# Rescheduling of the fused decoder-layer kernel: DMA pacing of the stacked q/k loads, PE/ACT/DVE order in self-attention, Pool dispatch, and weight loads around the expert phase

A Trainium2 kernel in raw Bass, reviewed for correctness before it was run.

## The reference

~~~python
import numpy as np
import jax
import jax.numpy as jnp
def _softmax(x, axis=-1):
    return jax.nn.softmax(x, axis=axis)
def _gelu(x):
    return jax.nn.gelu(x, approximate=True)
def _silu(x):
    return jax.nn.silu(x)
def _sigmoid(x):
    return jax.nn.sigmoid(x)
def _layernorm(x, axis=-1, eps=1e-05):
    m = jnp.mean(x, axis=axis, keepdims=True)
    v = jnp.var(x, axis=axis, keepdims=True)
    return (x - m) / jnp.sqrt(v + eps)
def _scatter_add(tgt, idx, src, axis=0):
    return tgt.at[idx].add(src)
def _segment_sum(src, seg, n):
    return jax.ops.segment_sum(src, seg, n)
kernel_name = 'mk_decoder_preln_d1_seqx_r4_dd1555'
def setup_inputs(seed: int=0):
    np.random.seed(seed)
    _w = jnp.asarray
    def _rec_inputs():
        import jax
        import jax.numpy as jnp
        _rk = jax.random.key(seed)
        x = -0.0002928 + 1 * jax.random.normal(jax.random.fold_in(_rk, 1), (16, 256, 256), jnp.float32)
        _lenS = 256 - jax.random.randint(jax.random.fold_in(_rk, 7), (16,), 0, max(1, 256 // 4) + 1, jnp.int32)
        _lenS2 = 120 - jax.random.randint(jax.random.fold_in(_rk, 8), (16,), 0, max(1, 120 // 4) + 1, jnp.int32)
        _ctx_1024P = jax.random.normal(jax.random.fold_in(_rk, 11), (16, 16, 256), jnp.float32)
        _ctx_1024c = jax.random.dirichlet(jax.random.fold_in(_rk, 511), 0.3 * jnp.ones((16,), jnp.float32), (16, 120))
        _ctx_1024t = jnp.einsum('bsk,bkd->bsd', _ctx_1024c, _ctx_1024P)
        _ctx_1024t = _ctx_1024t * jax.lax.rsqrt(jnp.mean(jnp.square(_ctx_1024t)) + 1e-12) * 0.953939
        ctx_1024 = -1.39393e-06 + 0.999914 * (_ctx_1024t + 0.3 * jax.random.normal(jax.random.fold_in(_rk, 611), (16, 120, 256), jnp.float32))
        _validS = jnp.arange(256)[None, :] < _lenS[:, None]
        _validS2 = jnp.arange(120)[None, :] < _lenS2[:, None]
        _causal = jnp.tril(jnp.ones((256, 256), dtype=bool))
        mask_Bx1xSxS2_ik1 = jnp.where(jnp.broadcast_to(_validS2[:, None, None, :], (16, 1, 256, 120)), 1, 0).astype(jnp.int32)
        return (x, ctx_1024, mask_Bx1xSxS2_ik1)
    x, ctx_1024, mask_Bx1xSxS2_ik1 = _rec_inputs()
    def _L0_attn_setup():
        import jax, jax.numpy as jnp
        import numpy as np
        H = 16
        WIN = 128
        G = 64
        MAXPOS = 2048
        key = jax.random.key(seed)
        ks = jax.random.split(key, 9)
        B, S, D = (4, 1024, 256)
        s = 1.0 / np.sqrt(D)
        return {'x': jax.random.normal(ks[0], (B, S, D), jnp.float32), 'pos_emb': jax.random.normal(ks[1], (MAXPOS, D), jnp.float32) * 0.02, 'global_memory': jax.random.normal(ks[2], (1, G, D), jnp.float32), 'conv_w': jax.random.normal(ks[3], (D, D, 4), jnp.float32) * s, 'conv_b': jax.random.normal(ks[4], (D,), jnp.float32) * 0.01, 'gate_w': jax.random.normal(ks[5], (2 * D, D), jnp.float32) * s, 'gate_b': jnp.zeros((D,), jnp.float32), 'out_w': jax.random.normal(ks[6], (D, D), jnp.float32) * s, 'out_b': jnp.zeros((D,), jnp.float32)}
    _L0_attn_all = _L0_attn_setup()
    _L0_attn_in = {k: v for k, v in _L0_attn_all.items() if k in ('pos_emb', 'global_memory', 'conv_w', 'conv_b', 'gate_w', 'gate_b', 'out_w', 'out_b')}
    del _L0_attn_all
    def _L0_xattn_setup():
        import jax, jax.numpy as jnp
        import numpy as np
        B, S, D, H = (2, 512, 256, 16)
        DK = D // H
        key = jax.random.key(seed)
        ks = jax.random.split(key, 8)
        inp = {'Q': jax.random.normal(ks[0], (B, S, D), dtype=jnp.float32), 'K': jax.random.normal(ks[1], (B, S, D), dtype=jnp.float32), 'V': jax.random.normal(ks[2], (B, S, D), dtype=jnp.float32), 'mask': jax.random.randint(ks[3], (B, 1, S, S), 0, 2, dtype=jnp.int32), 'Wq': jax.random.normal(ks[4], (D, D), dtype=jnp.float32) / np.sqrt(D), 'Wk': jax.random.normal(ks[5], (D, D), dtype=jnp.float32) / np.sqrt(D), 'Wv': jax.random.normal(ks[6], (D, D), dtype=jnp.float32) / np.sqrt(D), 'Wo': jax.random.normal(ks[7], (D, D), dtype=jnp.float32) / np.sqrt(D)}
        return inp
    _L0_xattn_all = _L0_xattn_setup()
    _L0_xattn_in = {k: v for k, v in _L0_xattn_all.items() if k in ('Wq', 'Wk', 'Wv', 'Wo')}
    del _L0_xattn_all
    def _L0_ffn_setup():
        import jax, jax.numpy as jnp
        import numpy as np
        NUM_EXPERTS = 8
        TOP_K = 2
        DIM = 256
        HIDDEN = 512
        BATCH, SEQ = (4, 512)
        key = jax.random.key(seed)
        k_x, k_r, k1, k2, k3 = jax.random.split(key, 5)
        scale = 0.02
        return {'x': jax.random.normal(k_x, (BATCH, SEQ, DIM), dtype=jnp.float32), 'router_w': jax.random.normal(k_r, (NUM_EXPERTS, DIM), dtype=jnp.float32) * scale, 'w1': jax.random.normal(k1, (NUM_EXPERTS, HIDDEN, DIM), dtype=jnp.float32) * scale, 'w2': jax.random.normal(k2, (NUM_EXPERTS, DIM, HIDDEN), dtype=jnp.float32) * scale, 'w3': jax.random.normal(k3, (NUM_EXPERTS, HIDDEN, DIM), dtype=jnp.float32) * scale}
    _L0_ffn_all = _L0_ffn_setup()
    _L0_ffn_in = {k: v for k, v in _L0_ffn_all.items() if k in ('router_w', 'w1', 'w2', 'w3')}
    del _L0_ffn_all
    return {'x': x, 'ctx_1024': ctx_1024, 'mask_Bx1xSxS2_ik1': mask_Bx1xSxS2_ik1, 'L0_attn_pos_emb': _L0_attn_in['pos_emb'], 'L0_attn_global_memory': _L0_attn_in['global_memory'], 'L0_attn_conv_w': _L0_attn_in['conv_w'], 'L0_attn_conv_b': _L0_attn_in['conv_b'], 'L0_attn_gate_w': _L0_attn_in['gate_w'], 'L0_attn_gate_b': _L0_attn_in['gate_b'], 'L0_attn_out_w': _L0_attn_in['out_w'], 'L0_attn_out_b': _L0_attn_in['out_b'], 'L0_xattn_Wq': _L0_xattn_in['Wq'], 'L0_xattn_Wk': _L0_xattn_in['Wk'], 'L0_xattn_Wv': _L0_xattn_in['Wv'], 'L0_xattn_Wo': _L0_xattn_in['Wo'], 'L0_ffn_router_w': _L0_ffn_in['router_w'], 'L0_ffn_w1': _L0_ffn_in['w1'], 'L0_ffn_w2': _L0_ffn_in['w2'], 'L0_ffn_w3': _L0_ffn_in['w3']}
def reference(x, ctx_1024, mask_Bx1xSxS2_ik1, L0_attn_pos_emb, L0_attn_global_memory, L0_attn_conv_w, L0_attn_conv_b, L0_attn_gate_w, L0_attn_gate_b, L0_attn_out_w, L0_attn_out_b, L0_xattn_Wq, L0_xattn_Wk, L0_xattn_Wv, L0_xattn_Wo, L0_ffn_router_w, L0_ffn_w1, L0_ffn_w2, L0_ffn_w3):
    import jax
    import jax.numpy as jnp
    def _L0_attn_ref(x, pos_emb, global_memory, conv_w, conv_b, gate_w, gate_b, out_w, out_b):
        import jax, jax.numpy as jnp
        import numpy as np
        H = 16
        WIN = 128
        G = 64
        MAXPOS = 2048
        B, S, D = x.shape
        hd = D // H
        scale = 1.0 / np.sqrt(hd)
        x = x + pos_emb[:S][None]
        pad = -S % WIN
        xp = jnp.pad(x, ((0, 0), (0, pad), (0, 0))) if pad else x
        nW = xp.shape[1] // WIN
        w = xp.reshape(B, nW, WIN, H, hd)
        attn = jnp.einsum('bnqhd,bnkhd->bnhqk', w, w) * scale
        attn = jax.nn.softmax(attn, axis=-1)
        local = jnp.einsum('bnhqk,bnkhd->bnqhd', attn, w)
        local = local.reshape(B, nW * WIN, D)[:, :S]
        comp = jax.lax.conv_general_dilated(x.transpose(0, 2, 1), conv_w, window_strides=(4,), padding='VALID', dimension_numbers=('NCH', 'OIH', 'NCH')) + conv_b[None, :, None]
        comp = comp.transpose(0, 2, 1)[:, :G]
        gt = jnp.concatenate([comp, jnp.broadcast_to(global_memory, (B, G, D))], axis=1)
        gt = gt.reshape(B, 2 * G, H, hd)
        xm = x.reshape(B, S, H, hd)
        ga = jax.nn.softmax(jnp.einsum('bshd,bghd->bhsg', xm, gt) * scale, axis=-1)
        glob = jnp.einsum('bhsg,bghd->bshd', ga, gt).reshape(B, S, D)
        mix = jax.nn.sigmoid(jnp.concatenate([local, glob], axis=-1) @ gate_w + gate_b)
        out = mix * local + (1.0 - mix) * glob
        return out @ out_w + out_b
    def _L0_xattn_ref(Q, K, V, mask, Wq, Wk, Wv, Wo):
        import jax, jax.numpy as jnp
        import numpy as np
        B, S, D, H = (2, 512, 256, 16)
        DK = D // H
        b, s, d = Q.shape
        q = (Q @ Wq.T).reshape(b, s, H, DK).transpose(0, 2, 1, 3)
        k = (K @ Wk.T).reshape(b, -1, H, DK).transpose(0, 2, 1, 3)
        v = (V @ Wv.T).reshape(b, -1, H, DK).transpose(0, 2, 1, 3)
        score = jnp.einsum('bhqd,bhkd->bhqk', q, k) / jnp.sqrt(jnp.float32(DK))
        score = jnp.where(mask == 0, jnp.float32(1e-09), score)
        attn = jax.nn.softmax(score, axis=-1)
        out = jnp.einsum('bhqk,bhkd->bhqd', attn, v)
        out = out.transpose(0, 2, 1, 3).reshape(b, s, d)
        return out @ Wo.T
    def _L0_ffn_ref(x, router_w, w1, w2, w3):
        import jax, jax.numpy as jnp
        import numpy as np
        NUM_EXPERTS = 8
        TOP_K = 2
        DIM = 256
        HIDDEN = 512
        BATCH, SEQ = (4, 512)
        B, S, D = x.shape
        E = router_w.shape[0]
        xf = x.reshape(-1, D)
        logits = xf @ router_w.T
        probs = jax.nn.softmax(logits, axis=-1)
        top_p, top_i = jax.lax.top_k(probs, TOP_K)
        top_p = top_p / jnp.sum(top_p, axis=-1, keepdims=True)
        cw = jnp.sum(top_p[..., None] * jax.nn.one_hot(top_i, E, dtype=xf.dtype), axis=1)
        out = jnp.zeros_like(xf)
        for e in range(E):
            h = jax.nn.silu(xf @ w1[e].T) * (xf @ w3[e].T)
            out = out + cw[:, e:e + 1] * (h @ w2[e].T)
        return out.reshape(B, S, D)
    x = x + _L0_attn_ref(_layernorm(x, axis=-1), L0_attn_pos_emb, L0_attn_global_memory, L0_attn_conv_w, L0_attn_conv_b, L0_attn_gate_w, L0_attn_gate_b, L0_attn_out_w, L0_attn_out_b)
    x = x + _L0_xattn_ref(_layernorm(x, axis=-1), ctx_1024, ctx_1024, mask_Bx1xSxS2_ik1, L0_xattn_Wq, L0_xattn_Wk, L0_xattn_Wv, L0_xattn_Wo)
    x = x + _L0_ffn_ref(_layernorm(x, axis=-1), L0_ffn_router_w, L0_ffn_w1, L0_ffn_w2, L0_ffn_w3)
    return x
_drawn_inputs = setup_inputs
def setup_inputs(seed=0):
    import zlib
    import numpy as np
    out = dict(_drawn_inputs(seed))
    spreads = {'L0_attn_gate_b': (0.0, 0.667), 'L0_attn_out_b': (0.0, 0.1)}
    factors = {'L0_attn_pos_emb': 3.201,
     'L0_attn_conv_b': 8.0,
     'L0_ffn_router_w': 5.203,
     'L0_ffn_w1': 4.505,
     'L0_ffn_w2': 4.458,
     'L0_ffn_w3': 4.463}
    for name, (base, spread) in spreads.items():
        noise = np.random.default_rng([zlib.crc32(name.encode()), seed]).standard_normal(out[name].shape)
        drawn = base * np.exp(spread * noise) if base else spread * noise
        out[name] = jnp.asarray(drawn.astype(out[name].dtype))
    for name, factor in factors.items():
        out[name] = (out[name] * factor).astype(out[name].dtype)
    return out
~~~

## The kernel before

This version passed the check below.

Parts that the change does not touch are left out, as marked.

~~~python
from contextlib import ExitStack
import numpy as np
import concourse.bass as bass
from concourse import mybir
F32 = mybir.dt.float32
BF16 = mybir.dt.bfloat16
I32 = mybir.dt.int32
U32 = mybir.dt.uint32
ALU = mybir.AluOpType
ACT = mybir.ActivationFunctionType
AX_X = mybir.AxisListType.X
P = 128
D = 256
DT = D // P
H = 16
HD = D // H
HU = H // DT
NB = 16
S = 256
NT = S // P
TILES = NB * NT
G = 64
CK = 4
KX = 120
E = 8
HID = 512
HT = HID // P
TOKENS = NB * S
TOP = 2
N_ST = (TOP * TOKENS + E * (P - 1)) // P
R_EARLY = NB // 2
N_EARLY = (TOP * R_EARLY * S - E * (P - 1) + P - 1) // P
N_LATE = N_ST - N_EARLY
SPARE = TOKENS + 1
CAP = TOKENS // P
N_TAB = (E - 1) * CAP + P
W13 = 2 * DT * HID
FIRST = 4
EPS = 1e-5
SCALE = 1.0 / float(np.sqrt(HD))
Q_PARTS = (0, 0, 0, 1, 1, 2)
K_PARTS = (0, 1, 2, 0, 1, 0)
SLOTS = len(Q_PARTS)
KS = SLOTS * HD
KX_ROWS = KS + HU
class Memory:
    def __init__(self, nc, a, ctx):
# ... lines 48 to 80 left out
        self.q_scr = [nc.dram_tensor(f"q_scr{i}", [3, D, S], BF16, kind="Internal").ap() for i in range(2)]
        self.k_scr = nc.dram_tensor("k_scr", [3, D, NB, KX], BF16, kind="Internal").ap()
        self.v_scr = nc.dram_tensor("v_scr", [NB, KX, H * 2 * HD], F32, kind="Internal").ap()
    def sb(self, name, shape, dt=F32, ctx=None):
        return (ctx or self.ctx).enter_context(self.nc.sbuf_tensor(name, shape, dt))
    def ps(self, name, shape):
        return self.ctx.enter_context(self.nc.psum_tensor(name, shape, F32))
    def sem(self, name):
        return self.ctx.enter_context(self.nc.semaphore(name))
def build(nc, a):
    with ExitStack() as ctx:
# ... lines 92 to 94 left out
        m.table = nc.dram_tensor("table", [N_TAB * P, 2], F32, kind="Internal").ap()
        m.xn_rows = nc.dram_tensor("xn_rows", [TOKENS + P, D], F32, kind="Internal").ap()
# ... lines 97 to 99 left out
def self_attention(m, ctx):
# ... lines 101 to 103 left out
    UPR = 2 * DT * NT
    OPR = UPR // 2
    R = 2
    NP = NB // R
    GK = 3 * G
# ... lines 109 to 153 left out
    w_scr = [nc.dram_tensor(f"w_scr{i}", [3, D, R * S], BF16, kind="Internal").ap() for i in range(2)]
    g_scr = [nc.dram_tensor(f"g_scr{i}", [3, D, GK], BF16, kind="Internal").ap() for i in range(2)]
# ... lines 156 to 179 left out
    N_FIRST, N_CONV, N_REST = 2 * 16, 4 * 16, 5 * 16
    side = [m.half[i].rearrange("p a b -> p (a b)") for i in range(2)]
    def unit(s):
        return s // 4, s % 2, s // 2 % 2
    def global_unit(b, s):
        return UPR // 2 * b + s // 2
    x_t = a["x"].rearrange("b (n p) d -> p (b n) d", p=P)
    def load_first_slots(queue, dst, scratch, parts, loaded, slots):
        for s in slots:
            queue.dma_start(dst[s:KS:SLOTS], scratch[parts[s]].rearrange("(h d) t -> d h t", d=HD))\
                .then_inc(loaded[s % 3], 16)
    first_row = w_scr[0][:, :, 0:S]
    def sync_program(sp):
        def load_x(p):
            t = R * NT * p
            if p > 1:
                sp.wait_ge(x_in[p % 2], 16 * (p // 2))
            sp.dma_start(m.xres[:, t:t + R * NT, :], x_t[:, t:t + R * NT, :]).then_inc(x_in[p % 2], 16)
        def stack(dst, scratch, parts, loaded, before, under_way, paced=True):
            for s, part in enumerate(parts):
                if paced and (s > 2 or under_way):
                    sp.wait_ge(loaded[s % 3], before + 16 * (s // 3))
                sp.dma_start(dst[s:KS:SLOTS], scratch[part].rearrange("(h d) t -> d h t", d=HD))\
                    .then_inc(loaded[s % 3], 16)
        def store_first_pair(r, stored):
            sp.wait_ge(w_split, 3 * r + 3)
            sp.dma_start(w_scr[0][:, :, r * S:(r + 1) * S].rearrange("c (k p) t -> p c k t", p=P), wp[:, :, :, r, :])\
                .then_inc(stored, 16)
        def stack_first_row():
            sp.wait_ge(row0_stored, 16)
            load_first_slots(sp, qs[0][:, :, 0, :], first_row, Q_PARTS, row0_stacked, range(SLOTS))
            load_first_slots(sp, ks[0][:, :, 0, :], first_row, K_PARTS, row0_stacked, range(4, SLOTS))
        def stack_second_row():
            rows = w_scr[0][:, :, S:2 * S]
            sp.wait_ge(w_stored, 16)
            stack(qs[0][:, :, 1, :], rows, Q_PARTS, w_stacked, 0, False)
            stack(ks[0][:, :, 1, :], rows, K_PARTS, w_stacked, 32, True)
        def load_first_g():
            sp.wait_ge(g_stored, 16)
            load_first_slots(sp, gs[0][:], g_scr[0], K_PARTS, g_stacked, range(3))
        def store_w(p):
            i = p % 2
            sp.wait_ge(w_split, 3 * R * (p + 1))
            for loaded in w_stacked:
                sp.wait_ge(loaded, 64 * p)
            sp.dma_start(w_scr[i].rearrange("c (k p) t -> p c k t", p=P), wp[:].rearrange("p c k r t -> p c k (r t)"))\
                .then_inc(w_stored, 16)
# ... lines 227 to 233 left out
        def store_g(p):
            i = p % 2
            sp.wait_ge(g_split, 3 * p + 3)
            if p > 0:
                for loaded in g_stacked:
                    sp.wait_ge(loaded, 32 * p)
            sp.dma_start(g_scr[i].rearrange("c (k p) t -> p c k t", p=P), gp[:]).then_inc(g_stored, 16)
        def load_g(p):
# ... lines 242 to 320 left out
    def gpsimd_program(pool):
# ... lines 322 to 352 left out
        def values_of(c):
            i, g = c % 2, slice(0, G) if c % R == 0 else slice(G, P)
            pool.wait_ge(w_done, c + 1)
            if c > 1:
                pool.wait_ge(valued, UPR * (c - 1))
            pool.tensor_copy(vl[i][:, :, :, 0:HD], w[c % 4][:].rearrange("p n (h d) -> p n h d", d=HD))\
                .then_inc(vl_done, 1)
# ... lines 360 to 441 left out
    def tensor_program(pe):
# ... lines 443 to 472 left out
        def scores(b, s):
# ... lines 474 to 476 left out
            if s == 0 and b == 0:
                for loaded in row0_stacked:
                    pe.wait_ge(loaded, 64)
            elif s == 0:
                for loaded in w_stacked:
                    pe.wait_ge(loaded, 64 * p + 64)
            if U > 1:
                pe.wait_ge(exped, U - 1)
            for h in range(HU):
                mm = pe.matmul(m.scores[0][:, h, :], ks[i][:, f * HU + h, r, n * P:(n + 1) * P],
                               qs[i][0:KS, f * HU + h, r, n * P:(n + 1) * P], start=(h % 4 == 0), stop=False,
                               skip_group_check=True)
            mm.then_inc(scored, 1)
        def queries_scores(b, s):
            n, kind, f = unit(s)
            p, r, U = b // R, b % R, UPR * b + s
            i = p % 2
            if s == 1:
                for loaded in g_stacked:
                    pe.wait_ge(loaded, 32 * p + 32)
            if U > 1:
                pe.wait_ge(maxed, U - 1)
            for h in range(HU):
                mm = pe.matmul(m.turn[:, h, :], qs[i][0:KS, f * HU + h, r, n * P:(n + 1) * P],
                               gs[i][0:KS, f * HU + h, r * G:r * G + P], start=(h % 4 == 0), stop=(h % 4 == 3),
                               skip_group_check=True)
            mm.then_inc(scored, 1)
        def turn_max(b, s):
            U = UPR * b + s
# ... lines 506 to 529 left out
        def values(b, s):
# ... lines 531 to 541 left out
            for g in range(2):
                for j in range(4):
                    h = 2 * j + g
                    v = vg[i][:, f * HU + h, :] if kind else vl[i][:, n, f * HU + h, :]
                    mm = pe.matmul(m.out[32 * j:32 * j + 32, 2 * kind + g, :], v, probs(U)[:, h, :], start=True,
                                   stop=True, tile_position=(0, 32 * j), skip_group_check=True)
            mm.then_inc(valued, 1)
        def first_scores():
            for i in range(3):
                pe.wait_ge(m.q_stacked[i], 32)
                pe.wait_ge(m.k_stacked[i], 32)
            for s in range(2):
                pe.wait_ge(exped, UPR * NB - 1 + s)
                for h in range(HU):
                    mm = pe.matmul(m.scores[s][:, h, 0:KX], m.qs[0][:, s * HU + h, 0:P], m.ks[0][:, s * HU + h, 0, :],
                                   start=(h % 4 == 0), stop=False, skip_group_check=True)
                mm.then_inc(m.scored, 1)
        def subtract_first_max():
            pe.wait_ge(m.maxed, 1)
# ... lines 561 to 580 left out
        def turn_c(c, bank):
# ... lines 582 to 585 left out
            mm.then_inc(cT_made, 1)
        def keys_values(c, bank):
            pe.wait_ge(cT_read, c + 1)
            for o in range(DT):
# ... lines 590 to 620 left out
        for b in range(NB + 1):
# ... lines 622 to 656 left out
                    pe.wait_ge(cT_read, b + 2)
                queries_scores(b, 3)
                subtract_max(b, 2)
            if old:
                if (nxt or last) and even:
                    pe.wait_ge(wT_read, b + 3)
                elif nxt:
                    pe.wait_ge(gT_read, p + 2)
                elif last:
                    pe.wait_ge(m.q_read, 2)
                else:
                    pe.wait_ge(proj_read, b - 1)
                gate(b - 1, 0)
            if some and even:
                values(b, 0)
                values(b, 1)
            if some:
                turn_max(b, 3)
            if more and even:
                keys_values(b + 1, side[0])
            if some:
                scores(b, 4)
            if some and not even:
                values(b, 0)
                values(b, 1)
            if (nxt or last) and even:
                turn_w(b + 3, side[1])
            if some:
                keys_scores(b, 3)
            if some:
                if more and even:
                    pe.wait_ge(k_read, b + 2)
                    pe.wait_ge(v_read, b + 2)
                if (nxt or last) and even:
                    pe.wait_ge(wT_read, b + 4)
                queries_scores(b, 5)
                subtract_max(b, 4)
            if old:
                pe.wait_ge(tanh_done, DT * (b - 1) + 1)
                gate(b - 1, 1)
            if some:
                values(b, 2)
                values(b, 3)
            if some:
                turn_max(b, 5)
            if more and not even:
                keys_values(b + 1, side[0])
            if some:
                scores(b, 6)
            if (nxt or last) and even:
                if old:
                    pe.wait_ge(tanh_done, DT * b)
                if nxt:
                    compress(p + 1, 0)
                else:
                    cross_queries(0)
            if some:
                keys_scores(b, 5)
            if some:
                if more and not even:
                    pe.wait_ge(k_read, b + 2)
                    pe.wait_ge(v_read, b + 2)
                queries_scores(b, 7)
                subtract_max(b, 6)
                if nxt and even:
                    compress(p + 1, 1)
                values(b, 4)
# ... lines 724 to 740 left out
    def scalar_program(act):
        def copy_wT(c, bank):
            act.wait_ge(wT_made, c + 1)
            if c > 1:
# ... lines 745 to 793 left out
        def exponentials(b, s):
            U = UPR * b + s
            act.wait_ge(shifted, U + 1)
            if s % 2 and U > 1:
                act.wait_ge(valued, U - 1)
            elif U > 3:
                act.wait_ge(valued, U - 3)
            act.activation(probs(U)[:], m.scores[s % 2][:], ACT.Exp, scale=SCALE).then_inc(exped, 1)
        def copy_max(b, s):
# ... lines 803 to 806 left out
        def first_exponentials():
            act.wait_ge(m.shifted, 1)
            act.wait_ge(valued, UPR * NB - 1)
            act.activation(m.first_probs[:, :, 0:KX], m.scores[0][:, :, 0:KX], ACT.Exp, scale=SCALE).then_inc(m.exped, 1)
        def squash(b, o):
# ... lines 812 to 833 left out
        act.wait_ge(mem_made, 1)
        act.copy(gT[:, :, G:2 * G], side[0][:, 0:DT * G].rearrange("p (k g) -> p k g", k=DT)).then_inc(mem_read, 1)
        act.wait_ge(mem_read, 1)
        act.wait_ge(row0_stored, 16)
# ... lines 838 to 846 left out
        for b in range(NB + 1):
# ... lines 848 to 856 left out
            if (nxt or last) and even:
                copy_wT(b + 2, m.misc[:])
            elif nxt:
                copy_gT(b // R + 1)
            elif last:
                copy_cross_queries(1)
            if some:
                exponentials(b, 1)
            if nxt and even:
                first_w(b + 2)
            elif nxt:
                first_g(b // R + 1)
            elif last and not even:
                first_q(1)
            if some:
                exponentials(b, 2)
            if old:
                squash(b - 1, 0)
            if some:
                copy_max(b, 3)
            if more and even:
                copy_keys_values(b + 1, side[0])
            if (nxt or last) and even:
                copy_wT(b + 3, side[1])
            if some:
                exponentials(b, 3)
            if nxt and even:
                first_w(b + 3)
            if some:
                exponentials(b, 4)
            if more and even:
                first_k(b + 1)
            if old:
                squash(b - 1, 1)
            if not some:
                first_exponentials()
            if some:
                copy_max(b, 5)
                if more and not even:
                    copy_keys_values(b + 1, side[0])
                exponentials(b, 5)
            if last and even:
                copy_cross_queries(0)
                first_q(0)
# ... lines 901 to 907 left out
    def vector_program(dve):
# ... lines 909 to 941 left out
        def maxima(b, s):
            n, kind, f = unit(s)
            U = UPR * b + s
            dve.wait_ge(scored, U + 1)
            if U > 1:
                dve.wait_ge(shifted, U - 1)
# ... lines 948 to 950 left out
        def turn_out(b, n, f):
            dve.wait_ge(valued, UPR * b + 4 * n + 2 * f + 2)
            dve.transpose(blocks[:].rearrange("p (q c) d -> p q c d", c=4), m.out[:].rearrange("p c (q t) -> p q c t", t=32))                .then_inc(out_copied, 1)
        def divide(b, n, f):
# ... lines 955 to 963 left out
        def first_maxima():
            sc = m.scores[0][:, :, 0:KX]
            dve.wait_ge(pool_set, 9)
            dve.wait_ge(m.zero_done, 1)
            dve.wait_ge(m.scored, 1)
            dve.copy_predicated(sc, m.zero[0][:, 0, :].unsqueeze(1).broadcast_to((P, HU, KX)),
                                m.masked_score[:].unsqueeze(2).broadcast_to((P, HU, KX))).then_inc(m.masked, 1)
            dve.wait_ge(m.masked, 1)
            dve.tensor_reduce(m.first_rowmax[:], sc, AX_X, ALU.max).then_inc(m.maxed, 1)
        def mix_row(b):
# ... lines 974 to 979 left out
            dve.scalar_tensor_tensor(mixT[:], mixT[:], 0.5, attT[b % 2][:, DT:2 * DT, :], ALU.mult, ALU.add)\
                .then_inc(mixed, 1)
        def residual(b):
            x = m.xres[:, NT * b:NT * b + NT, :]
            dve.wait_ge(proj_made, b + 1)
# ... lines 985 to 1004 left out
        normalise(2)
        dve.tensor_scalar(m.neg_ident[:], m.ident[:], -1.0, None, ALU.mult).then_inc(dve_set, 1)
        dve.wait_ge(conv_in, N_CONV)
        dve.wait_ge(pool_set, 9)
        for i, g in enumerate((slice(G, P), slice(0, G))):
            dve.tensor_copy(vg[i][g, :, 0:HD], memory[g, :].rearrange("p (h d) -> p h d", d=HD)).then_inc(dve_set, 1)
        add_conv_bias(0)
        for i in range(2):
            dve.tensor_copy(gs[i][KS:, :, :].rearrange("j (f h) g -> j f h g", f=DT),
                            m.ident[KS:KX_ROWS, KS:KX_ROWS].unsqueeze(1).unsqueeze(3).broadcast_to((HU, DT, HU, GK)))\
                .then_inc(dve_set, 1)
        maxima(0, 0)
        apply_norm(2)
        for b in range(NB + 1):
            some, more, old, even = b < NB, b < NB - 1, b > 0, b % R == 0
            ahead, nxt = b + 3 < NB + R, b // R + 1 < NP
            if some:
                maxima(b, 1)
            if old:
                turn_out(b - 1, 1, 1)
            if ahead:
                normalise(b + 3)
            if some:
                maxima(b, 2)
            if old:
                divide(b - 1, 1, 1)
            if not some:
                first_maxima()
            if some:
                maxima(b, 3)
            if ahead:
                apply_norm(b + 3)
            if some:
                if even:
                    turn_out(b, 0, 0)
                    maxima(b, 4)
                else:
                    maxima(b, 4)
                    turn_out(b, 0, 0)
                divide(b, 0, 0)
                maxima(b, 5)
                turn_out(b, 0, 1)
                maxima(b, 6)
            if old:
                mix_row(b - 1)
            if some:
                maxima(b, 7)
                divide(b, 0, 1)
            if nxt and even:
                add_conv_bias(b // R + 1)
            if some:
                turn_out(b, 1, 0)
            if more:
                maxima(b + 1, 0)
            if some:
                divide(b, 1, 0)
            if old:
                residual(b - 1)
    with nc.Block() as block:
        block.sync(sync_program)
        block.gpsimd(gpsimd_program)
        block.tensor(tensor_program)
        block.scalar(scalar_program)
        block.vector(vector_program)
def cross_and_experts(m, ctx):
    nc, a = m.nc, m.a
    sb = lambda n, s, dt=F32: m.sb(n, s, dt, ctx)
    sem = lambda n: m.sem("xa_" + n)
    UPR = DT * NT
    R = 2
    wq, wo, qs, ks, mask, zero, q_scr = m.wq, m.wo, m.qs, m.ks, m.mask, m.zero, m.q_scr
    mask_in, zero_done, q_made, q_read, q_stored, q_stacked, k_stacked = (
        m.mask_in, m.zero_done, m.q_made, m.q_read, m.q_stored, m.q_stacked, m.k_stacked)
    masked_score = m.masked_score
    xn = sb("xn", [P, NT, D])
# ... lines 1080 to 1180 left out
    BATCHES = NB // R
    T = R * NT
# ... lines 1183 to 1192 left out
    def sync_program(sp):
# ... lines 1194 to 1209 left out
        def load_w2(i):
            sp.dma_start(w2s[:, NT * i:NT * i + NT, :], w2_t[:, NT * i:NT * i + NT, :]).then_inc(w2_in, 16)
        def load_w13(place, named, i, loaded):
            sp.reg_load(expert_reg, named[0:1, i:i + 1])
            expert = sp.snap(expert_reg, min_val=0, max_val=E - 1)
            for j, name in enumerate(("w1T", "w3T")):
                w_t = a[name].rearrange("e (k p) h -> p (e k) h", p=P)
                sp.dma_start(place.rearrange("p (j k h) -> p j k h", j=2, k=DT)[:, j],
                             w_t[:, bass.ds(expert * DT, DT), :]).then_inc(loaded, 16)
        def load_rank(i):
            if i > 2:
                sp.wait_ge(w13_in[i % 3], 32 * (i // 3))
# ... lines 1222 to 1224 left out
        def load_routing():
            sp.dma_start(before_f[:], a["before"]).then_inc(route_in, 16)
            sp.dma_start(iota_e[:], wide_in("iota_e")).then_inc(route_in, 16)
            sp.dma_start(iota_t[:], wide_in("iota_t")).then_inc(route_in, 16)
# ... lines 1229 to 1233 left out
        def store_blank():
            tab = m.table.rearrange("(r l) c -> r (l c)", l=P)
            sp.wait_ge(tables_set, 3)
            for r in range(0, N_TAB, P):
                n = min(P, N_TAB - r)
                sp.dma_start(tab[r:r + n, :], blank[0:n].rearrange("p l c -> p (l c)")).then_inc(spares_stored, 16)
        def stack(dst, parts, part_rows, loaded, before, half):
            for i in range(3):
                if half:
                    sp.wait_ge(loaded[i], before + 16)
                s = 3 * half + i
                sp.dma_start(dst[s:KS:SLOTS], part_rows(parts[s])).then_inc(loaded[i], 16)
        def store_q(b):
            sp.wait_ge(q_split, 3 * (b - R) + 3)
            for loaded in q_stacked:
                sp.wait_ge(loaded, 32 * b)
            sp.dma_start(q_scr[b % 2].rearrange("c (k p) t -> p c k t", p=P), qp[:]).then_inc(q_stored, 16)
        def stack_q(b, half):
            i = b % 2
            if half == 0:
                sp.wait_ge(q_stored, 16 * b + 16)
                sp.wait_ge(scored, UPR * (b - 1))
            stack(qs[i], Q_PARTS, lambda part: q_scr[i][part].rearrange("(h d) t -> d h t", d=HD), q_stacked, 32 * b, half)
        def stack_k(p, half):
            if half == 0:
                for loaded in k_stacked:
                    sp.wait_ge(loaded, 32 * p)
                if p > 1:
                    sp.wait_ge(scored, R * UPR * (p - 1))
            rows = lambda part: m.k_scr[part, :, R * p:R * p + R, :].rearrange("(h d) r t -> d h (r t)", d=HD)
            stack(ks[p % 2].rearrange("k h r t -> k h (r t)"), K_PARTS, rows, k_stacked, 32 * p, half)
        def load_v(b):
            if b > 2:
                sp.wait_ge(valued, UPR * (b - 2))
            sp.dma_start(vx[b % 3][:].rearrange("k h d -> k (h d)"), m.v_scr[b]).then_inc(v_in[b % 3], 16)
        load_v(0)
# ... lines 1270 to 1273 left out
        for b in range(NB):
# ... lines 1275 to 1282 left out
                store_x(b - 2)
                store_norm(b - 2)
            if nxt_k:
                stack_k(b // R + 1, 1)
            if b < NB - 2:
                store_q(b + 2)
            if b < NB - 3:
                load_mask(b + 3)
            load_w2(b)
            if b == 1:
                load_routing()
            if b == 3:
                store_blank()
            if b < NB - 2:
                load_v(b + 2)
            if b == NB - 2:
                sp.wait_ge(ordered, 1)
                load_rank(0)
        sp.wait_ge(listed, 2)
        sp.wait_ge(scored, UPR * (NB - 1))
        load_first(1)
        load_first(2)
        load_rank(1)
        load_rank(2)
        store_x(NB - 2)
        sp.wait_ge(scored, UPR * NB)
        load_rank(3)
        load_rank(4)
        store_norm(NB - 2)
        sp.wait_ge(turned, UPR * NB)
        load_rank(5)
        sp.wait_ge(valued, UPR * NB)
        load_rank(6)
        store_x(NB - 1)
        load_rank(7)
        store_norm(NB - 1)
        sp.wait_ge(y_added, 16 * N_ST)
    def gpsimd_program(pool):
        def deviations(b):
            c = b - R
            pool.wait_ge(mv_done, NT * c + NT)
            if c > 0:
# ... lines 1325 to 1345 left out
        def set_tables():
            pool.wait_ge(route_in, 7 * 16)
            pool.tensor_copy(before[:], before_f[:]).then_inc(tables_set, 1)
            pool.tensor_scalar(base[:], iota_e[:], float(CAP * P), None, ALU.mult).then_inc(tables_set, 1)
            pool.tensor_scalar(blank[:, :, 0:1], iota_p[:].unsqueeze(2), float(SPARE), None, ALU.add)\
                .then_inc(tables_set, 1)
            for j in range(TOP):
                pool.tensor_copy(entry[:, :, j, 0:1], token1[:].unsqueeze(2)).then_inc(tables_set, 1)
        def dispatch(row, stores=range(NT * TOP)):
            k, i = row // R, row % R
            pool.wait_ge(slotted, k + 1)
# ... lines 1357 to 1363 left out
        def fetch_records(late, stored):
# ... lines 1365 to 1367 left out
            pool.indirect_dma_start(records[late][:].rearrange("r l c -> r (l c)"), None,
                                    m.table.rearrange("(r l) c -> r (l c)", l=P),
                                    bass.IndirectOffsetOnAxis(ap=source_i[late][0:n], axis=0)).then_inc(records_in, 16)
        def gather(r):
            if r == 0:
                pool.wait_ge(records_read, 1)
# ... lines 1374 to 1411 left out
            pool.wait_ge(q_split, 3 * c + 2)
            pool.tensor_tensor(qp[:, 2, :, :], rest[:], qp[:, 1, :, :], ALU.subtract).then_inc(q_split, 1)
        pool.memset(zeros[:], 0.0).then_inc(pool_set, 1)
        pool.memset(ones[:], 1.0).then_inc(pool_set, 1)
        pool.memset(blank[:], 0.0).then_inc(pool_set, 1)
        pool.wait_ge(pool_set, 3)
        deviations(R)
        for b in range(NB - 1):
            routed = b >= 6
            if b > 1:
                row_deviations(b - 2)
            if b == R_EARLY + 6:
                fetch_records(0, TOP * NT * R_EARLY)
            if routed:
                dispatch(b - 6, (0,))
            if b < NB - 3:
                deviations(b + 3)
            if routed:
                dispatch(b - 6, (1, 2))
            if b < NB - 2:
                split_row(b + 2)
                make_zero(b + 2)
            if b == 2:
                set_tables()
            if routed:
                dispatch(b - 6, (3,))
        row_deviations(NB - 3)
        for r in range(4):
            gather(r)
        dispatch(NB - 7)
        row_deviations(NB - 2)
        dispatch(NB - 6)
        for n in range(N_ST + 1):
            if n + 4 < N_ST:
                gather(n + 4)
            if n >= 1:
                add_rows(n - 1)
            if n == 2:
                row_deviations(NB - 1)
            if n == 1 or n == 3:
                dispatch(NB - 5, (n - 1, n))
            if 4 <= n < 12:
                dispatch(NB - 4 + (n - 4) // 4, ((n - 4) % 4,))
            if 12 <= n < 16:
                dispatch(NB - 2 + (n - 12) // 2, (2 * (n % 2), 2 * (n % 2) + 1))
            if n == 16:
                fetch_records(1, TOP * TILES)
    def tensor_program(pe):
# ... lines 1460 to 1475 left out
        def scores(b, s):
            n, f = s // DT, s % DT
            i, U = b % 2, UPR * b + s
            if s == 0:
                for loaded in q_stacked:
                    pe.wait_ge(loaded, 32 * b + 32)
                for loaded in k_stacked:
                    pe.wait_ge(loaded, 32 * (b // R) + 32)
            if U > 1:
                pe.wait_ge(exped, U - 1)
            for h in range(HU):
                mm = pe.matmul(m.scores[s % 2][:, h, 0:KX], qs[i][:, f * HU + h, n * P:(n + 1) * P],
                               ks[b // R % 2][:, f * HU + h, b % R, :], start=(h % 4 == 0), stop=False, skip_group_check=True)
            mm.then_inc(scored, 1)
        def subtract_max(b, s):
            pe.wait_ge(maxed, UPR * b + s + 1)
# ... lines 1492 to 1496 left out
        def turn(b, s):
            U = UPR * b + s
# ... lines 1499 to 1503 left out
            for h in range(HU):
                mm = pe.transpose(m.turn[0:KX, h, :], probs[s % 2][:, h, 0:KX], m.ident[:])
            mm.then_inc(turned, 1)
        def values(b, s):
            f, U = s % DT, UPR * b + s
# ... lines 1509 to 1513 left out
            for h in range(HU):
                j = h % 4
                mm = pe.matmul(m.out[32 * j:32 * j + 32, 2 * f + h // 4, :], vx[b % 3][:, f * HU + h, :],
                               probsT[s % 2][0:KX, h, :], start=True, stop=True, tile_position=(0, 32 * j),
                               skip_group_check=True)
            mm.then_inc(valued, 1)
        def turn_back(b, n):
            pe.wait_ge(out_copied, NT * b + n + 1)
# ... lines 1522 to 1593 left out
        def count_within():
# ... lines 1595 to 1598 left out
            mm.then_inc(lanes_counted, 1)
        def turn_x(r):
            if r == 0:
                pe.wait_ge(turn_read, UPR * NB)
# ... lines 1603 to 1705 left out
                turn_att(b - 1, 1)
            subtract_max(b, 3)
            turn(b, 2)
            values(b, 1)
            if old:
                project(b - 1, 1)
        expert_reg = pe.alloc_register("expert")
        r = NB - 1
        pe.wait_ge(listed, 2)
        expert = expert_of(0)
        pe.wait_ge(proj_read, NT * r)
        turn_back(r, 0)
        turn(r, 3)
        values(r, 2)
        turn_att(r, 0)
        values(r, 3)
        turn_x(0)
        project(r, 0)
        hidden(0)
        pe.wait_ge(proj_read, NT * r + 1)
        turn_back(r, 1)
        turn_x(1)
        hidden(1)
        turn_att(r, 1)
        turn_x(2)
        outputs(0, expert)
        project(r, 1)
        for n in range(2, N_ST + 1):
            if n == N_EARLY + 1:
                pe.wait_ge(listed, 4)
            expert = expert_of(n - 1)
            if n < N_ST - 1:
                hidden(n)
            elif n == N_ST - 1:
                outputs(n - 1, expert)
                hidden(n)
                continue
            if n + 1 < N_ST:
                turn_x(n + 1)
            outputs(n - 1, expert)
            if n == 3:
# ... lines 1747 to 1762 left out
    def scalar_program(act):
# ... lines 1764 to 1791 left out
        def exponentials(b, s):
            U = UPR * b + s
            act.wait_ge(shifted, U + 1)
            if U > 1:
                act.wait_ge(turned, U - 1)
            act.activation(probs[s % 2][:, :, 0:KX], m.scores[s % 2][:, :, 0:KX], ACT.Exp, scale=SCALE)\
                .then_inc(exped, 1)
        def evacuate(b, s):
            U = UPR * b + s
            act.wait_ge(turned, U + 1)
            if U > 1:
                act.wait_ge(valued, U - 1)
            act.copy(probsT[s % 2][0:KX, :, :], m.turn[0:KX, :, :]).then_inc(turn_read, 1)
        def copy_out(b, s):
            U = UPR * b + s
            o = U // 2
            act.wait_ge(valued, U + 1)
            if o > 1:
                act.wait_ge(back_made, o - 1)
# ... lines 1811 to 1814 left out
        def copy_bT(r):
# ... lines 1816 to 1818 left out
            act.copy(bT[:], m.half[1].rearrange("p (k n) t -> p k (n t)", k=DT)).then_inc(bT_read, 1)
        def copy_xT(r):
            act.wait_ge(x_turned, r + 1)
            if r > 1:
# ... lines 1823 to 1842 left out
        for b in range(NB):
# ... lines 1844 to 1867 left out
            exponentials(b, 2)
            evacuate(b, 1)
            if not old:
                copy_q(b + 2)
                first_q(b + 2)
            if old:
                copy_attT(b - 1, 1)
            exponentials(b, 3)
            evacuate(b, 2)
            copy_out(b, 1)
            if b < NB - 3:
                apply_norm(b + 3)
        r = NB - 1
        evacuate(r, 3)
        fade(0)
        copy_attT(r, 0)
        copy_out(r, 3)
        copy_xT(0)
        activate(0)
        copy_xT(1)
        activate(1)
        copy_attT(r, 1)
        apply_row_norm(NB - 2)
        copy_xT(2)
        place_reg = act.alloc_register("place_of")
        for n in range(2, N_ST):
            if n == 2:
                copy_w13(3)
            activate(n)
            if n + 1 < N_ST:
                copy_xT(n + 1)
            if n == N_EARLY - 2:
                act.wait_ge(listed, 4)
            if n + 2 < N_ST:
                copy_w13(n + 2)
            if n == 4:
                copy_bT(NB - 2)
                apply_row_norm(NB - 1)
# ... lines 1906 to 1909 left out
    def vector_program(dve):
# ... lines 1911 to 2058 left out
        def fill_gaps():
# ... lines 2060 to 2065 left out
            dve.tensor_tensor(out_row[:], slot_row[:, N_EARLY:], way[:], ALU.add).then_inc(slots_done, 1)
        def multiply(r):
            dve.wait_ge(silu_done, r + 1)
            if r > 1:
# ... lines 2070 to 2076 left out
        def row_statistics(r):
# ... lines 2078 to 2083 left out
            for n in range(NT):
                dve.bn_aggr(bmv[:, n, :], bstats[:, n, :]).then_inc(bmv_done, 1)
        def maxima(b, s):
            n, U = s // DT, UPR * b + s
            sc = m.scores[s % 2][:, :, 0:KX]
            if s == 0:
                dve.wait_ge(zero_done, b + 1)
            dve.wait_ge(scored, U + 1)
            if s == 0 and b > 2:
                copy_logits(b - 3)
# ... lines 2094 to 2099 left out
        def divide(b, n):
# ... lines 2101 to 2106 left out
            dve.tensor_tensor(att[:].rearrange("p (h d) -> p h d", d=HD), sums[:, :, 0:HD],
                              rec[:].broadcast_to((P, H, HD)), ALU.mult).then_inc(back_read, 1)
        def residual(b, n):
            t = NT * b + n
            x = m.xres[:, t, :]
# ... lines 2112 to 2114 left out
        for b in range(NB):
# ... lines 2116 to 2147 left out
                rank_experts()
            if b == R_EARLY + 5:
                order_weights()
                name_experts(0, N_EARLY, taken_cum)
            if not more:
                copy_logits(NB - 3)
        r = NB - 1
        divide(r, 0)
        residual(r, 0)
        divide(r, 1)
        share(0)
        multiply(0)
        choose(BATCHES - 2)
        multiply(1)
        residual(r, 1)
        row_statistics(r)
        scale(0)
        for n in range(2, N_ST + 1):
            if n < N_ST:
                multiply(n)
            scale(n - 1)
            if n == 4:
                copy_counts(BATCHES - 2)
                place(BATCHES - 2)
            if n == 6:
                copy_logits(NB - 2)
            if n == 9:
                copy_logits(NB - 1)
                choose(BATCHES - 1)
            if n == 11:
                copy_counts(BATCHES - 1)
                place(BATCHES - 1)
            if n == 12:
                ends = late_tiles()
            if n == 13:
                late_sources(ends)
            if n == 14:
                name_experts(N_EARLY, N_LATE, ends)
            if n == 15:
                mark_last(ends)
# ... lines 2188 to 2222 left out
def kernel(**inputs):
# ... lines 2224 to 2227 left out
    aps = {name[3:]: nc.dram_tensor(name, array.shape, mybir.dt.from_np(array.dtype), kind="ExternalInput").ap()
           for name, array in arrays.items()}
    aps["out"] = nc.dram_tensor("out", (NB, S, D), F32, kind="ExternalOutput").ap()
# ... lines 2231 to 2233 left out
~~~

## The change

The change removes stalls from a hand-synchronised decoder layer without changing its arithmetic. In self-attention the stacked q/k loads may run two deep on each semaphore, score matmuls are issued ahead of the cross key/value projections, and the residual add moves past the next row's first maxima. In the cross-attention and expert phase, the weights of ranks 1 and 2 are loaded earlier, Pool scatter stores are paced by PE progress, and the first and last expert tiles are reordered so that PE, ACT and DVE wait less.

~~~diff
--- before.py
+++ after.py
@@ -196,10 +196,10 @@
                 sp.wait_ge(x_in[p % 2], 16 * (p // 2))
             sp.dma_start(m.xres[:, t:t + R * NT, :], x_t[:, t:t + R * NT, :]).then_inc(x_in[p % 2], 16)
         def stack(dst, scratch, parts, loaded, before, under_way, paced=True):
             for s, part in enumerate(parts):
-                if paced and (s > 2 or under_way):
-                    sp.wait_ge(loaded[s % 3], before + 16 * (s // 3))
+                if paced and under_way:
+                    sp.wait_ge(loaded[s % 3], before - 32 + 16 * (s // 3) + 16)
                 sp.dma_start(dst[s:KS:SLOTS], scratch[part].rearrange("(h d) t -> d h t", d=HD))\
                     .then_inc(loaded[s % 3], 16)
         def store_first_pair(r, stored):
             sp.wait_ge(w_split, 3 * r + 3)
@@ -671,17 +671,16 @@
                 values(b, 0)
                 values(b, 1)
             if some:
                 turn_max(b, 3)
-            if more and even:
-                keys_values(b + 1, side[0])
-            if some:
                 scores(b, 4)
             if some and not even:
                 values(b, 0)
                 values(b, 1)
             if (nxt or last) and even:
                 turn_w(b + 3, side[1])
+            if more and even:
+                keys_values(b + 1, side[0])
             if some:
                 keys_scores(b, 3)
             if some:
                 if more and even:
@@ -698,12 +697,11 @@
                 values(b, 2)
                 values(b, 3)
             if some:
                 turn_max(b, 5)
+                scores(b, 6)
             if more and not even:
                 keys_values(b + 1, side[0])
-            if some:
-                scores(b, 6)
             if (nxt or last) and even:
                 if old:
                     pe.wait_ge(tanh_done, DT * b)
                 if nxt:
@@ -873,12 +871,12 @@
             if old:
                 squash(b - 1, 0)
             if some:
                 copy_max(b, 3)
+            if (nxt or last) and even:
+                copy_wT(b + 3, side[1])
             if more and even:
                 copy_keys_values(b + 1, side[0])
-            if (nxt or last) and even:
-                copy_wT(b + 3, side[1])
             if some:
                 exponentials(b, 3)
             if nxt and even:
                 first_w(b + 3)
@@ -1019,8 +1017,10 @@
             some, more, old, even = b < NB, b < NB - 1, b > 0, b % R == 0
             ahead, nxt = b + 3 < NB + R, b // R + 1 < NP
             if some:
                 maxima(b, 1)
+            if b > 1:
+                residual(b - 2)
             if old:
                 turn_out(b - 1, 1, 1)
             if ahead:
                 normalise(b + 3)
@@ -1044,12 +1044,12 @@
                 divide(b, 0, 0)
                 maxima(b, 5)
                 turn_out(b, 0, 1)
                 maxima(b, 6)
+                maxima(b, 7)
             if old:
                 mix_row(b - 1)
             if some:
-                maxima(b, 7)
                 divide(b, 0, 1)
             if nxt and even:
                 add_conv_bias(b // R + 1)
             if some:
@@ -1057,9 +1057,9 @@
             if more:
                 maxima(b + 1, 0)
             if some:
                 divide(b, 1, 0)
-            if old:
+            if not some:
                 residual(b - 1)
     with nc.Block() as block:
         block.sync(sync_program)
         block.gpsimd(gpsimd_program)
@@ -1297,14 +1297,14 @@
                 load_v(b + 2)
             if b == NB - 2:
                 sp.wait_ge(ordered, 1)
                 load_rank(0)
+                load_rank(1)
+                load_rank(2)
         sp.wait_ge(listed, 2)
         sp.wait_ge(scored, UPR * (NB - 1))
         load_first(1)
         load_first(2)
-        load_rank(1)
-        load_rank(2)
         store_x(NB - 2)
         sp.wait_ge(scored, UPR * NB)
         load_rank(3)
         load_rank(4)
@@ -1426,20 +1426,32 @@
                 dispatch(b - 6, (0,))
             if b < NB - 3:
                 deviations(b + 3)
             if routed:
-                dispatch(b - 6, (1, 2))
+                dispatch(b - 6, (1,))
             if b < NB - 2:
                 split_row(b + 2)
                 make_zero(b + 2)
             if b == 2:
                 set_tables()
             if routed:
+                dispatch(b - 6, (2,))
+                pool.wait_ge(valued, UPR * b + 2)
                 dispatch(b - 6, (3,))
         row_deviations(NB - 3)
-        for r in range(4):
-            gather(r)
-        dispatch(NB - 7)
+        r = NB - 1
+        gather(0)
+        gather(1)
+        pool.wait_ge(scored, UPR * NB)
+        dispatch(NB - 7, (0,))
+        gather(2)
+        pool.wait_ge(turned, UPR * r + 2)
+        dispatch(NB - 7, (1,))
+        gather(3)
+        pool.wait_ge(turned, UPR * r + 3)
+        dispatch(NB - 7, (2,))
+        pool.wait_ge(turned, UPR * NB)
+        dispatch(NB - 7, (3,))
         row_deviations(NB - 2)
         dispatch(NB - 6)
         for n in range(N_ST + 1):
             if n + 4 < N_ST:
@@ -1720,12 +1732,12 @@
         turn_att(r, 0)
         values(r, 3)
         turn_x(0)
         project(r, 0)
+        turn_x(1)
         hidden(0)
         pe.wait_ge(proj_read, NT * r + 1)
         turn_back(r, 1)
-        turn_x(1)
         hidden(1)
         turn_att(r, 1)
         turn_x(2)
         outputs(0, expert)
@@ -1882,10 +1894,10 @@
         fade(0)
         copy_attT(r, 0)
         copy_out(r, 3)
         copy_xT(0)
+        copy_xT(1)
         activate(0)
-        copy_xT(1)
         activate(1)
         copy_attT(r, 1)
         apply_row_norm(NB - 2)
         copy_xT(2)
@@ -2162,11 +2174,13 @@
         residual(r, 1)
         row_statistics(r)
         scale(0)
         for n in range(2, N_ST + 1):
-            if n < N_ST:
+            if n < N_ST - 1:
                 multiply(n)
             scale(n - 1)
+            if n == N_ST - 1:
+                multiply(n)
             if n == 4:
                 copy_counts(BATCHES - 2)
                 place(BATCHES - 2)
             if n == 6:
~~~

## The check

The check is the build for the chip, then a run in the instruction-level simulator with its race detector on. The run must end, and the outputs must be finite and agree with the reference within bounds. The ways it can end:

A. it passes
B. a data race: two accesses to the same memory (SBUF, PSUM or DRAM) that nothing orders, a PSUM bank conflict among them
C. a semaphore race: a wait that different increments can meet, or an increment or clear that is not ordered with a wait and can change what the wait sees
D. deadlock or hang: instructions wait on each other for ever, whether the build finds the cycle, the simulator stops, or the run times out
E. NaN or inf turns up in an output or on the way
F. wrong values: finite, but they differ from the reference by more than the check allows
G. a read of memory that was never written or still holds another tile's data, or an access out of bounds
H. the build refuses the kernel: no space, an operand or instruction that the hardware rules do not allow, or a check of the builder such as low-precision accumulation
I. the chip stops the program with an error

## The review, before the run

**1. `stack` in self-attention, semaphores `w_stacked[0..2]` (least trusted).**
Each of the three semaphores receives slots `s` and `s+3` of q, then slots `s` and `s+3` of k, at 16 each. That is 64 per pair, which matches `pe.wait_ge(loaded, 64 * p + 64)`.

The old wait was `before + 16 * (s // 3)`, the full sum of everything issued so far on that semaphore. At most one DMA per semaphore was in flight when SP waited, so the value had one meaning.

The new code waits only `if paced and under_way`, for `before - 32 + 16 * (s // 3) + 16`. In `stack_second_row`, q is called with `before=0, under_way=False`, so all six q loads go out with no wait. Semaphore 0 then has q slots 0 and 3 in flight together.

- k slot 0 (`before=32`) waits for 16. Either q load can supply it, or a mixture of their per-engine increments.
- k slot 3 waits for 32 while q slot 3 and k slot 0 may both be open. q0+q3 meets it, and so does q0+k0.

Nothing orders the increments of those DMAs. Sharing SP's queue does not help: the Trainium skill's DMA page says completion is not FIFO per issuing engine, and that a partial wait with two DMAs on one semaphore can pass early.

No data is consumed on these waits and PE waits for the total, so values would stay right. The wait is still ambiguous and the second increment is unordered with it, which is what a semaphore race check looks for.

The rest of the file avoids this pattern. `load_rank` waits for `32 * (i // 3)` before reusing `w13_in`, `load_x` waits on `x_in[p % 2]`, and the cross `stack` waits for `before + 16`. The unpaced `load_first_slots` is safe because PE's wait on `row0_stacked` asks for the total of 64. The faulty path runs near the start of the kernel.

**2. PE/ACT order around `keys_values`.**
On even rows PE now issues `scores(b,4)`, `turn_w`, `keys_values`. ACT was swapped to match, with `copy_wT` before `copy_keys_values`. `scores(b,4)` needs `exponentials(b,2)`, which ACT runs before `copy_max(b,3)`. The waits on `k_read`, `v_read` and `wT_read` still precede `queries_scores(b,5)`. On odd rows `scores(b,6)` needs `exponentials(b,4)`, also earlier on ACT. Safe.

**3. DVE `residual` and `maxima(b,7)`.**
Each row is still added once: `residual(b-2)` for b=2..16 covers rows 0..14, and the tail covers row 15. The PE wait `proj_read, b - 1` at b=16 needs 15, supplied by `residual(14)` at the head of that DVE trip. A cycle would need PE to wait on `proj_read` before issuing `queries_scores(b,1)`. That code is not shown. `maxima(b,7)` does not depend on `mix_row(b-1)`. Small deadlock risk.

**4. Early `load_rank(1)` and `load_rank(2)`.**
They lose `scored >= UPR*(NB-1)`. If their places overlay `qs[0]`, this is a data race. Ranks 3 to 6 have their own release waits and ranks 1 and 2 never did, so dedicated space is plausible. The placement is not shown. Their semaphore indices 1 and 2 are fresh.

**5. Pool pacing.**
`valued >= UPR*b+2` follows `split_row(b+2)` and `make_zero(b+2)`, so PE is not starved. After the loop, row 9's stores 0..3 each appear once. The `scored` and `turned` targets are at most 64, all reached by PE without those stores. Safe.

**6. Expert head and tail.**
`turn_x(1)` now follows `project(r,0)`, and ACT runs `copy_xT(1)` before `activate(0)`, so the orders agree. N_ST is 71. At n=70 PE already issues `outputs(69)` before `hidden(70)`, matching `scale(69)` then `multiply(70)`. Every tile is multiplied and scaled once.

**7. Shapes, dtypes, numerics.**
No operand, layout or arithmetic changes.

Chances: A 14%, B 11%, C 66%, D 6%, E 0.5%, F 1%, G 0.5%, H 0.5%, I 0.5%.
Forecast: C.

## The result

The version failed with a semaphore race.

~~~text
SemaphoreRace: SP (I-91) waits for semaphore $141 sa_w_stacked0 >= 16, which can be met by SP (I-84) (incremented it to 16) and also by SP (I-87) (incremented it to 32): on hardware the wait may pass after either.
~~~

## The repair

A later version passed the same check. Against the failing version:

~~~diff
--- before.py
+++ after.py
@@ -191,20 +191,20 @@
     first_row = w_scr[0][:, :, 0:S]
     def sync_program(sp):
         def load_x(p):
             t = R * NT * p
             if p > 1:
                 sp.wait_ge(x_in[p % 2], 16 * (p // 2))
             sp.dma_start(m.xres[:, t:t + R * NT, :], x_t[:, t:t + R * NT, :]).then_inc(x_in[p % 2], 16)
         def stack(dst, scratch, parts, loaded, before, under_way, paced=True):
             for s, part in enumerate(parts):
-                if paced and under_way:
-                    sp.wait_ge(loaded[s % 3], before - 32 + 16 * (s // 3) + 16)
+                if paced and under_way and s < 3:
+                    sp.wait_ge(loaded[s], before)
                 sp.dma_start(dst[s:KS:SLOTS], scratch[part].rearrange("(h d) t -> d h t", d=HD))\
                     .then_inc(loaded[s % 3], 16)
         def store_first_pair(r, stored):
             sp.wait_ge(w_split, 3 * r + 3)
             sp.dma_start(w_scr[0][:, :, r * S:(r + 1) * S].rearrange("c (k p) t -> p c k t", p=P), wp[:, :, :, r, :])\
                 .then_inc(stored, 16)
         def stack_first_row():
             sp.wait_ge(row0_stored, 16)
             load_first_slots(sp, qs[0][:, :, 0, :], first_row, Q_PARTS, row0_stacked, range(SLOTS))
~~~

## Why

**The fault.** It is in the self-attention `stack`. The old guard was `if paced and (s > 2 or under_way):` with the wait `before + 16 * (s // 3)`. The new guard is `if paced and under_way:` with `sp.wait_ge(loaded[s % 3], before - 32 + 16 * (s // 3) + 16)`.

The call that trips is in `stack_second_row`:

- `stack(qs[0][:, :, 1, :], rows, Q_PARTS, w_stacked, 0, False)` has `under_way` false. All six q loads are now issued without a wait. Slots 0 and 3 both add 16 to `w_stacked[0]`.
- `stack(ks[0][:, :, 1, :], rows, K_PARTS, w_stacked, 32, True)` follows. For slot 0 the wait is 32 - 32 + 0 + 16 = 16 on `w_stacked[0]`.

When SP reaches that wait, two loads that may add to the semaphore are open, worth 32 in total, and the wait asks for 16. Either load can supply it.

This is the tool's message: `sa_w_stacked0 >= 16` can be met by I-84 (to 16) and by I-87 (to 32). The two are three instructions apart, as slots 0 and 3 are. They are also the first two increments of that semaphore in the printed code.

**Why the old version passed.** Q slot 3 waited for 16 while only slot 0 had been issued. K slot 0 waited for 32, the whole sum of slots 0 and 3. Every wait in these two calls asked for everything issued so far on its semaphore, so it had one meaning.

**A second wait of the same kind.** For k slot 3 the new formula gives 32 - 32 + 16 + 16 = 32. By then q0, q3 and k0 may have added up to 48. Any two of the three give 32. The tool reported only the first wait, so whether it would also have refused this one is not run.

**The repair.** The guard becomes `if paced and under_way and s < 3:` and the wait `sp.wait_ge(loaded[s], before)`. For k this is 32 on each semaphore, exactly the sum of the two q loads already issued. K slot `s` is not issued until the wait has passed, so nothing else can contribute. Slots 3 to 5 then go out with no wait, which removes the second ambiguous wait as well.

PE still asks for the total with `pe.wait_ge(loaded, 64 * p + 64)`, that is two q and two k loads of 16 each. This is a cure and not a silencing: two loads still share a semaphore in flight, but no wait in the printed code asks for a part of their sum.

The repair consists of those two lines only. The reorderings of PE, ACT, DVE and Pool, and the earlier `load_rank(1)` and `load_rank(2)`, stay in the version that passed. They have nothing to do with the failure, and that run clears them for this check.

**Not settled.** Six consecutive q loads from I-84 would end at I-89, so I-90 before the reported wait is not accounted for. The calls of `stack` for later pairs are among the lines left out. Whether the old formula or the repaired one is faster is not run.

## On a chip

In the printed code probably no wrong values: the wait only paces SP, and PE reads the stacks after the full total, so passing early would merely put more loads in flight. The wait would still not mean that q slot 0 has landed, since the Trainium skill's DMA page ("DMA: Bandwidth & Descriptors") says that two DMAs sharing a semaphore can satisfy a partial wait early and reports stale data where such a wait guarded data. This rests on the code and that page; no chip run is shown.

## The review in hindsight

The forecast was right, and so was the place. The deciding step was to put numbers into the new formula for the actual call: `before=32`, slot 0, wait 16, with q slots 0 and 3 both issued under `under_way=False`. The tool then named exactly that pair of increments.

The review also worked out the second wait, 32 with q0, q3 and k0 possibly open, which the tool did not report. It separated the ambiguity of the wait from any damage to data by noting that PE waits for the total, and it kept most of its weight on C for that reason.

Its remaining worries, the place of the early rank loads and the order of `residual` against PE, were given small chances. The repaired version keeps those lines and passed. The two runs show no flaw in it.

## What to carry to other kernels

When a change lets more DMAs run at once on one semaphore, list for every wait which increments have been issued by then and add them up. A wait for the whole sum can be met in one way as long as nothing more is issued on that semaphore before it passes; a wait for part of it can be met by different DMAs when they are in flight together, with no wait for the earlier one before the later is issued, and issuing them from the same queue does not order their completions. Pace by the full total of what has been issued, or give each load in flight its own semaphore. The check refused the ambiguous wait here although, in the printed code, it only throttles and guards no data.
